# A change to a kernel

A Trainium2 kernel in raw Bass. Each change is traced through the code before it is run; then its result is given, and at the end why.

## The inputs

From the reference program:

~~~python
kernel_name = 'mk_hybrid_d1_jaxref_r4_9c7f5c'
~~~

The reference program's inputs, by name, type and shape:

~~~text
L0_attn_a_x: float32 [2, 1024, 512]
L0_attn_a_Wq: float32 [512, 512]
L0_attn_a_bq: float32 [512]
L0_attn_a_Wk: float32 [512, 512]
L0_attn_a_bk: float32 [512]
L0_attn_a_Wv: float32 [512, 512]
L0_attn_a_bv: float32 [512]
L0_attn_a_Wbeta: float32 [512, 4]
L0_attn_a_bbeta: float32 [4]
L0_attn_a_Walpha: float32 [512, 4]
L0_attn_a_balpha: float32 [4]
L0_attn_b_W_q: float32 [512, 512]
L0_attn_b_W_k: float32 [512, 512]
L0_attn_b_W_v: float32 [512, 512]
L0_attn_b_W_o: float32 [512, 512]
L0_ffn_wq_gate: int32 [1408, 512]
L0_ffn_s_gate: float32 [1408]
L0_ffn_wq_up: int32 [1408, 512]
L0_ffn_s_up: float32 [1408]
L0_ffn_wq_down: int32 [512, 1408]
L0_ffn_s_down: float32 [512]
~~~

## The kernel

This version passes the check below. Parts that the changes do not touch are left out, as marked.

~~~python
from contextlib import ExitStack
import concourse.bass as bass
from concourse import mybir
F32 = mybir.dt.float32
F32R = mybir.dt.float32r
BF16 = mybir.dt.bfloat16
F16 = mybir.dt.float16
I32 = mybir.dt.int32
ALU = mybir.AluOpType
ACT = mybir.ActivationFunctionType
AX = mybir.AxisListType
P = 128
BATCHES = 2
TOKENS = 2048
D = 512
KT = D // P
HEADS = D // P
AB = 2 * HEADS
HID = 1408
JT = HID // P
GT = 4
GROUP = GT * P
BT = 2 * GT
BTOK = BT * P
# ... lines 25 to 72 left out
def hybrid_layer_kernel(nc, x, wq, wk, wv, w_ab, bq, bk, bv, b_ab,
                        wqT, wkT, wvT, wo, gateT, s_gate, upT, s_up, downT, s_down, out):
    base = (nc.sbuf_base + 63) // 64 * 64
    def at(name, offset, cols, dtype=F32):
        return nc.alloc_sbuf_tensor_at(name, [P, cols], dtype, offset=base + offset)
    xres = at("xres", 0, 16 * D)
# ... lines 79 to 81 left out
    Z = 77824
    xq = at("xq", Z, 5120, F16)
    xt_hi = at("xt_hi", 77824, KT * BTOK, F32R)
    xt_lo = at("xt_lo", 94208, KT * BTOK, F32R)
    XB = (32768 + 16 * HID, Z + 16384)
    xb_hi = [at(f"xb_hi{b}", XB[b], KT * BTOK, F16) for b in range(2)]
    xb_lo = [at(f"xb_lo{b}", XB[b] + 8192, KT * BTOK, F16) for b in range(2)]
# ... lines 89 to 95 left out
    sd_rows = at("sd_rows", CONST + 512, D)
# ... lines 97 to 100 left out
    wd_scale = at("wd_scale", W2 + 61312, JT)
    wd_bias = at("wd_bias", W2 + 61376, JT)
    xn = at("xn", CONST + 2560, 2 * D)
    sg_col = at("sg_col", CONST + 6656, JT)
    su_col = at("su_col", CONST + 6720, JT)
    sg_xs = at("sg_xs", CONST + 7168, JT)
    su_c = at("su_c", CONST + 7232, JT)
# ... lines 108 to 172 left out
    p2 = at("p2", Z + 121344, JT)
    p2_inv = at("p2_inv", Z + 121408, JT)
    pow_mask = at("pow_mask", Z + 121472, JT, I32)
    hid_hi = at("hid_hi", Z + 16384, JT * BTOK, F16)
    hid_lo = at("hid_lo", Z + 38912, JT * BTOK, F16)
# ... lines 178 to 187 left out
    yt = at("yt", Z + 81920, 2 * D)
    y_low = [at("y_low0", Z + 102400, D), at("y_low1", Z + 69632, D)]
# ... lines 190 to 203 left out
    v_hi = at("v_hi", Z + 49152, BT * D, F16)
    v_lo = at("v_lo", Z + 57344, BT * D, F16)
# ... lines 206 to 211 left out
    probs = [at("probs0", Z + 77824, BTOK), at("probs1", Z + 81920, BTOK)]
    turned_hi = [at(f"turned_hi{b}", (Z + 45056, Z + 6144)[b], BTOK, F16) for b in range(2)]
    turned_lo = [at(f"turned_lo{b}", (Z + 47104, Z + 8192)[b], BTOK, F16) for b in range(2)]
    cla_dram = nc.dram_tensor("cla_dram", [4 * 4 * HEADS, P], F32, kind="Internal").ap()
    psum = nc.alloc_psum_tensor("psum", [P, 8 * 512], F32)
    def bank(i, n=1):
        return psum[:, i * 512:(i + n) * 512]
    def sem(name):
        return nc.alloc_semaphore(name)
    filled = [sem(f"psum_filled{i}") for i in range(8)]
    drained = [sem(f"psum_drained{i}") for i in range(8)]
    x_in = [sem(f"x_in{t}") for t in range(GT)]
# ... lines 224 to 242 left out
    x_out = sem("x_out")
# ... lines 244 to 288 left out
    x_34_lo = sem("x_34_lo")
    silu1_done = sem("silu1_done")
    silu2_done = sem("silu2_done")
    hid2_done = sem("hid2_done")
    hid1_hi_done = sem("hid1_hi_done")
    hid2_hi_done = sem("hid2_hi_done")
    hid1_rest = sem("hid1_rest")
    hid2_rest = sem("hid2_rest")
    hid1_lo_done = sem("hid1_lo_done")
    hid2_lo_done = sem("hid2_lo_done")
    y_low_done = sem("y_low_done")
# ... lines 300 to 305 stand in the diff
    wqT_hi_done = sem("wqT_hi_done")
    vo_hi_done = sem("vo_hi_done")
    vo_split = sem("vo_split")
    mid_squared = sem("mid_squared")
    g_scale_done = sem("g_scale_done")
    v_scale_done = sem("v_scale_done")
    scales_step = sem("scales_step")
    mid_hi_done = sem("mid_hi_done")
    a2_hi_done = sem("a2_hi_done")
    a1_hi_done = sem("a1_hi_done")
    a1_lo_done = sem("a1_lo_done")
# ... lines 317 to 341 left out
    def prep_x(phase, b, l):
        if phase == "start":
            tile = l
        elif l < 4:
            tile = b * BT + 4 + l
        else:
            tile = (1 - b) * BT + l - 4
        return xres[:, tile * D:(tile + 1) * D]
# ... lines 350 to 372 left out
    def x_row(q, l):
        tile = SET_BATCH[q] * BT + l // 2 + 4 * (l % 2)
        return xres[:, tile * D:(tile + 1) * D]
    def four_cols(t, first, width, i):
        return t[:, first:first + 4 * width].rearrange("p (k n) -> p k n", k=4)[:, :, i * P:(i + 1) * P]
    def x_ab(q, i, low):
        if q in (B0, B1):
            return four_cols((xb_hi, xb_lo)[low][q - B0], 0, BTOK, i)
        return four_cols(xf, (AB_HI, AB_LO)[low] * GROUP, GROUP, i)
    def x_12(q, i, low):
        if q in (B0, B1):
            return four_cols((xs_hi, xs_lo)[low][q - B0], 0, GROUP, i)
        return four_cols(xf, (T12_HI, T12_LO)[low] * GROUP, GROUP, i)
# ... lines 386 to 389 left out
    def x_2(q, i, low):
        if q in (B0, B1):
            return four_cols((xb_hi, xb_lo)[low][q - B0], 0, BTOK, 4 + i)
        return x_pair(xq, 8, i) if low else x_pair(xf, B2_HI, i)
    def x_2_cols(q):
        return slice(0, 4 * P) if q in (B0, B1) else slice(2 * P, 4 * P)
# ... lines 396 to 404 left out
    def x_operand(piece, k, low):
        if piece in (1, 2):
            block = (AB_LO if low else AB_HI) + 2 * (piece - 1) + k
        elif piece in (5, 6):
            block = (T12_LO if low else T12_HI) + 2 * (piece - 5) + k
        elif piece == 3 and not low:
            block = B2_HI + k
        elif piece in (7, 4) and not low:
# ... lines 413 to 423 left out
    def alpha(j, i):
        return j % 2, 4 * (j // 2) + i
    def beta_use(j):
        return 2, j
    def delta(j, i):
        return 3 + j % 2, 2 * (j // 2) + i
    def down_hi(t):
        return (5, t // 2) if t % 2 == 0 else (7, t // 2)
    def down_lo(t):
        return (6, t // 2) if t % 2 == 0 else (2, JT + t // 2)
    def w_down(j):
# ... lines 435 to 440 stand in the diff
        return 8 * blk + t + 1
    def pT(b, i):
        if i < 3:
            return tuple(t[b][:, :].rearrange("p (g n) -> p g n", g=2) for t in (turned_hi, turned_lo))
        if (b, i) in ((1, BT - 1), (1, BT - 2)):
            c = BTOK * (BT - 1 - i)
            return tuple(t[:, c:c + BTOK].rearrange("p (g n) -> p g n", g=2) for t in (s_hi, s_lo))
        return tuple(t[b][:, :].rearrange("p (k n) -> p k n", k=KT)[:, 0:2, GROUP:BTOK] for t in (xb_hi, xb_lo))
    def pT_tile(t, k):
        return t[:, k // 4, (k % 4) * P:(k % 4 + 1) * P]
    V_USE = ((4, 0), (5, 0), (6, 0), (7, 1))
# ... lines 452 to 478 left out
    def right_operand(piece, k, b):
        if piece in (1, 2, 3):
            c = (k if piece == 1 else k + 2) * BTOK + (GROUP if piece == 3 else 0)
# ... lines 482 to 487 left out
    def turn_use(b, i):
        return (4, 16) if (b, i) == (1, BT - 1) else (2, i)
    class Use:
# ... lines 491 to 494 left out
        def free(self, use):
            self.eng.wait_ge(drained[use[0]], self.value(use))
        def full(self, use):
            self.eng.wait_ge(filled[use[0]], self.value(use))
        def read_out(self, use):
            self.eng.wait_ge(drained[use[0]], self.value(use) + 1)
    block = nc.Block()
    def cols(t, i, n=D):
        return t[:, i * n:(i + 1) * n]
    with block as blk:
        @blk.sync
        def _(sp):
            for i in range(8):
                sp.sem_inc(drained[i], 1)
            xv = x.rearrange("(g t p) d -> g p t d", p=P, t=GT)
            xs = [xres[:, g * GT * D:(g + 1) * GT * D].rearrange("p (t d) -> p t d", d=D) for g in range(4)]
            def weights(dst, src, s):
                sp.dma_start(dst.rearrange("p (k n) -> p k n", k=src.shape[0] // P),
                             src.rearrange("(k p) n -> p k n", p=P)).then_inc(s, 16)
            for t in range(GT):
                sp.dma_start(xres[:, t * D:(t + 1) * D], x[t * P:(t + 1) * P, :]).then_inc(x_in[t], 16)
            sp.wait_ge(wab_zero, 1)
            raw = wab_raw[:, :].rearrange("p (k n) -> p k n", k=KT)
            sp.dma_start(raw[:, :, 0:2 * AB], w_ab.rearrange("(k p) n -> p k n", p=P)).then_inc(wab_in, 16)
# ... lines 519 to 521 left out
            sp.dma_start(bk_rows[:, :], bk.partition_broadcast(P)).then_inc(rows_in, 16)
            sp.dma_start(bv_rows[:, :], bv.partition_broadcast(P)).then_inc(rows_in, 16)
            sp.dma_start(ab_bias[:, :], b_ab.partition_broadcast(P)).then_inc(rows_in, 16)
            sp.dma_start(bq_col[:, :], bq).then_inc(rows_in, 16)
            for g in range(1, 4):
                sp.dma_start(xs[g], xv[g]).then_inc(x_rest_in, 16)
            sp.dma_start(sg_col[:, :], s_gate).then_inc(cols_in, 16)
            sp.dma_start(su_col[:, :], s_up).then_inc(cols_in, 16)
            def cla_to_dram(b, s):
                g = 2 * b + s
                sp.wait_ge(cla_rows_done, g + 1)
                sp.dma_start(cla_dram[16 * g:16 * g + 16, :], cla_rows[0:16, :]).then_inc(cla_out, 16)
                sp.wait_ge(cla_out, 16 * (g + 1))
            def cla_to_all(b, s, c):
                n = 8 * b + 4 * s + c
                if n > 1:
                    sp.wait_ge(decay_done, n - 1)
                sp.dma_start(cla_wide[n % 2][:, :].rearrange("p (h d) -> p h d", h=HEADS),
# ... lines 540 to 549 left out
            sp.wait_ge(gu_ready, 4)
# ... lines 551 to 558 left out
            use = Use(sp, "A", 1)
            for h in (2, 3):
                use.full(a_job(1, 3 + h))
            weights(qk_raw[:, 0:KT * D], wqT, wqT_in)
            for c in (2, 3):
                cla_to_all(1, 1, c)
            use.full(k_job(1, 3))
            weights(qk_raw[:, KT * D:2 * KT * D], wkT, wkT_in)
            use.full(v_job(1, 3))
            weights(wvT_raw[:, :], wvT, wvT_in)
            for k in range(KT):
                sp.dma_start(wo_raw[k][:, :], wo[k * P:(k + 1) * P, :]).then_inc(wo_in, 16)
            use.read_out((7, 7))
            sp.dma_start(sd_rows[:, :], s_down.partition_broadcast(P)).then_inc(sd_in, 16)
            for v_use in V_USE:
                Use(sp, "mid", 0).full(v_use)
# ... lines 575 to 585 stand in the diff
                pool.wait_ge(ln_var_done, ln_n("A", b, l) + 1)
                r = l % 4
                nc.gpsimd.tensor_tensor(ln_rstd[:, r:r + 1], ln_var[:, r:r + 1], minus_half[:, 0:1],
                                        ALU.pow).then_inc(ln_rstd_done, 1)
            def x_rstd(q, *rows):
                for l in rows:
                    pool.wait_ge(ln_var_done, ln_n("X", q, l) + 1)
                    nc.gpsimd.tensor_tensor(xrstd[:, l:l + 1], xvar[:, l:l + 1], minus_half[:, 0:1],
                                            ALU.pow).then_inc(ln_rstd_done, 1)
            def x_sums(q, i):
# ... lines 596 to 634 left out
            low, raw = (w[:, :].rearrange("p (k n) -> p k n", k=KT)[:, :, AB:2 * AB] for w in (wab, wab_raw))
            nc.gpsimd.tensor_tensor(low, raw, low.bitcast(F32), ALU.subtract).then_inc(wab_lo_done, 1)
# ... lines 637 to 641 left out
            for b in range(BATCHES):
                def scale_k(s, c):
# ... lines 644 to 654 left out
                    nc.gpsimd.tensor_tensor(kscale[:, r:r + 4], kscale[:, r:r + 4],
                                            beta[:, 16 * s + 4 * c:16 * s + 4 * c + 4],
                                            ALU.mult).then_inc(kscale_step, 1)
                    pool.wait_ge(kscale_step, n * 3 + 3)
                    kv = cols(kn, c % 2).rearrange("p (h d) -> p h d", h=HEADS)
                    nc.gpsimd.tensor_tensor(kv, kv, kscale[:, r:r + 4].unsqueeze(2).broadcast_to([P, HEADS, P]),
                                            ALU.mult).then_inc(k_scaled, 1)
# ... lines 662 to 668 left out
                def weight_k(s, c):
# ... lines 670 to 672 left out
                    nc.gpsimd.tensor_tensor(kw[:, :].rearrange("p (h d) -> p h d", h=HEADS), kv,
                                            dv.broadcast_to([P, HEADS, P]), ALU.mult).then_inc(kw_ready, 1)
# ... lines 675 to 700 left out
            def ffn(phase, b):
                blk = BLOCK[phase, b]
                u = Use(pool, phase, b)
                def hid_second(j):
                    n = JT * blk + j
# ... lines 706 to 709 left out
                    nc.gpsimd.tensor_tensor(hid2[:, :], up2[:, :], gate2[:, :], ALU.mult).then_inc(hid2_done, 1)
                def rest(hid, hi_done, rest_done, j, half):
                    pool.wait_ge(hi_done, JT * blk + j + 1)
                    nc.gpsimd.tensor_tensor(hid[:, :], hid[:, :], hid_part(hid_hi, j, half),
                                            ALU.subtract).then_inc(rest_done, 1)
                for j in range(JT + 2):
# ... lines 716 to 718 left out
                    if 0 < j < JT + 1:
                        rest(hid1, hid1_hi_done, hid1_rest, j - 1, 0)
                    if blk == 0 and j == 0:
                        Use(pool, "mid", 0).read_out((3, 1))
                        nc.gpsimd.tensor_tensor(v_scale[:, :], v_mean[:, :], minus_half[:, 0:1],
                                                ALU.pow).then_inc(v_scale_done, 1)
                    if blk == 0 and 2 <= j < 5:
                        for d in {2: (1, 3), 3: (5, 7), 4: (9,)}[j]:
                            pool.wait_ge(wd_scaled, 2)
                            pool.wait_ge(da_in if d < 6 else db_in, 16)
                            nc.gpsimd.tensor_scalar(w_down(d), codes_down(d), -ZERO_POINT, wd_scale[:, d:d + 1],
                                                    ALU.add, ALU.mult).then_inc(wd_ready_pool, 1)
                    if blk < 3 and j in (3, 5, 7, 9):
# ... lines 732 to 737 stand in the diff
                                                ALU.mult).then_inc(y_low_scaled, 1)
                        pool.wait_ge(y_low_scaled, t + 1)
                        nc.gpsimd.tensor_tensor(y_low[t % 2][:, :], y_low[t % 2][:, :],
                                                xres[:, (BT + t) * D:(BT + t + 1) * D],
                                                ALU.add).then_inc(y_scaled, 1)
                        continue
                    u.read_out(down_hi(t))
                    if n == 0:
                        pool.wait_ge(sd_in, 16)
                    nc.gpsimd.tensor_tensor(cols(yt, t % 2), cols(yt, t % 2), sd_rows[:, :],
                                            ALU.mult).then_inc(y_scaled, 1)
# ... lines 749 to 811 left out
        def _(act):
            def split_hi(phase, b, l):
                use = prep_use(phase, l)
                Use(act, phase, b).full(use)
# ... lines 816 to 818 left out
            def x_copy(q, i):
                phase, b, first, _ = x_banks(q, i)
                n = 4 * q + i
                Use(act, phase, b).full(first)
# ... lines 823 to 826 left out
            def x_row_highs(q, i):
                phase, b, first, second = x_banks(q, i)
                v = X_PLACE[q]
                Use(act, phase, b).full(second)
# ... lines 831 to 863 left out
            for b in range(BATCHES):
                u = Use(act, "A", b)
                def logits_row(s):
                    use = a_job(s, 0)
                    u.full(use)
# ... lines 869 to 885 left out
                def q_out(s, h):
                    use = a_job(s, 3 + h)
                    u.full(use)
                    nc.scalar.activation(qT[:, h * GROUP:(h + 1) * GROUP], bank(use[0]), ACT.Identity,
                                         bias=bq_col[:, h:h + 1]).then_inc(drained[use[0]], 1)
                def gate_decays(s):
                    g = 2 * b + s
                    u.full((3, 6 * s + 1))
# ... lines 894 to 900 left out
                def kT_out(s, c):
                    use = (3, 6 * s + 2 + c)
                    u.full(use)
                    nc.scalar.activation(kT[:, :], bank(3), ACT.Copy).then_inc(drained[3], 1)
                def decay_out(s, c):
# ... lines 906 to 909 left out
                    elif b > 0:
                        Use(act, "A", 0).read_out((5, 2 * BT - 2))
# ... lines 912 to 963 left out
            def ffn(phase, b, extra):
                blk = BLOCK[phase, b]
                u = Use(act, phase, b)
                def first_sum(j):
                    u.full(alpha(j, 0))
# ... lines 969 to 990 left out
                def low(hid, rest_done, lo_done, j, half):
                    act.wait_ge(rest_done, JT * blk + j + 1)
# ... lines 993 to 1008 left out
                for t in range(BT):
                    u.full(down_lo(t))
                    if t > 1:
                        if blk == 3:
                            act.wait_ge(x_updated, updates(blk, t - 2))
                        else:
                            u.read_out(down_hi(t - 2))
                    nc.scalar.activation(y_low[t % 2][:, :], bank(down_lo(t)[0]), ACT.Copy,
                                         scale=1.0 / LO).then_inc(drained[down_lo(t)[0]], 1)
# ... lines 1018 to 1197 left out
        def _(dve):
            def stats(b, l):
# ... lines 1200 to 1204 left out
                nc.vector.tensor_scalar(ln_var[:, r:r + 1], ln_mv[:, 2 * r + 1:2 * r + 2], LN_EPS, None,
                                        ALU.add).then_inc(ln_var_done, 1)
            def normalise(phase, b, l):
                r = l % 4
                dve.wait_ge(ln_rstd_done, ln_n(phase, b, l) + 1)
                nc.vector.tensor_scalar(cols(xn, l % 2), prep_x(phase, b, l), ln_mv[:, 2 * r:2 * r + 1],
                                        ln_rstd[:, r:r + 1], ALU.subtract, ALU.mult).then_inc(ln_xn_done, 1)
# ... lines 1212 to 1216 left out
            def x_stats(q, l):
# ... lines 1218 to 1222 left out
                nc.vector.tensor_scalar(xvar[:, l:l + 1], xmv[:, 2 * l + 1:2 * l + 2], LN_EPS, XS ** -2,
                                        ALU.add, ALU.mult).then_inc(ln_var_done, 1)
            def x_normalise(q, i):
                for l in (2 * i, 2 * i + 1):
                    dve.wait_ge(ln_rstd_done, ln_n("X", q, l) + 1)
                    nc.vector.tensor_scalar(cols(xn, l % 2), x_row(q, l), xmv[:, 2 * l:2 * l + 1],
                                            xrstd[:, l:l + 1], ALU.subtract, ALU.mult).then_inc(ln_xn_done, 1)
# ... lines 1230 to 1255 left out
            def stats_pair(l):
                for r in (l, l + 1):
                    dve.wait_ge(x_in[r], 16)
                    nc.vector.bn_stats(ln_bn[:, 6 * r:6 * r + 6], xres[:, r * D:(r + 1) * D]).then_inc(ln_bn_done, 1)
# ... lines 1260 to 1264 left out
                nc.vector.tensor_scalar(ln_var[:, l:l + 2], var, LN_EPS, None, ALU.add).then_inc(ln_var_done, 2)
# ... lines 1266 to 1284 left out
            nc.vector.tensor_tensor(cols(kn, 0), bank(first_k[0]), bk_rows[:, :],
                                    ALU.add).then_inc(drained[first_k[0]], 1)
# ... lines 1287 to 1292 left out
            for b in range(BATCHES):
# ... lines 1294 to 1298 left out
                def k_out(s, c):
                    use = k_job(s, c)
                    u.full(use)
                    nc.vector.tensor_tensor(cols(kn, c % 2), bank(use[0]), bk_rows[:, :],
                                            ALU.add).then_inc(drained[use[0]], 1)
                def v_out(s, c):
                    use = v_job(s, c)
                    u.full(use)
                    nc.vector.tensor_tensor(cols(vn, c % 2), bank(use[0]), bv_rows[:, :],
                                            ALU.add).then_inc(drained[use[0]], 1)
                def gate_a(s):
# ... lines 1310 to 1312 left out
                    nc.vector.tensor_tensor(z3, parts[:, :, 0:AB], ab_bias[:, :].unsqueeze(1).broadcast_to([P, 4, AB]),
                                            ALU.add).then_inc(z_half, 1)
                    dve.wait_ge(z_half, b * 2 + (s + 1))
                    nc.vector.tensor_tensor(z3, parts[:, :, AB:2 * AB], z3, ALU.add).then_inc(drained[3], 1)
# ... lines 1317 to 1322 left out
                def gate_b(s):
                    g = b * 16 + 8 * s
                    dve.wait_ge(gate_act, b * 6 + (3 * s + 1))
                    nc.vector.tensor_scalar(g_u[:, :], g_e[:, :], 1.0, None, ALU.add).then_inc(gate_dve, 1)
# ... lines 1327 to 1329 left out
                    nc.vector.tensor_scalar(g_a[:, :], g_r[:, 0:16], 1e-6, None, ALU.add).then_inc(gate_dve, 1)
# ... lines 1331 to 1333 left out
                    nc.vector.tensor_tensor(g_c2[:, :], g_c[:, :], g_r[:, 16:32], ALU.mult).then_inc(gate_dve, 1)
# ... lines 1335 to 1338 left out
                def gate_c(s):
                    g = b * 16 + 8 * s
                    o = slice(16 * s, 16 * s + 16)
                    dve.wait_ge(gate_act, b * 6 + (3 * s + 3))
                    dve.wait_ge(gate_dve, g + 7)
                    nc.vector.tensor_tensor(beta[:, o], g_zm[:, :], g_lb[:, :], ALU.add).then_inc(gate_dve, 1)
                def attn_out(s, c):
                    n = 4 * s + c
                    u.full((5, 2 * n))
                    dve.wait_ge(decay_done, b * 8 + (n + 1))
                    nc.vector.tensor_tensor(attnT[:, :], bank(5), decay[:, :], ALU.mult).then_inc(drained[5], 1)
                def state_out(s, c):
                    n = 4 * s + c
                    u.free((5, 2 * n + 1))
                    u.full((5, 2 * n + 1))
# ... lines 1354 to 1356 left out
                    for h in range(HEADS):
                        i = 32 * s + 16 + 4 * c + h
                        hs = slice(h * P, (h + 1) * P)
                        last = nc.vector.scalar_tensor_tensor(out=state[:, hs], in0=state[:, hs],
                                                              scalar=decays[:, i:i + 1], in1=bank(5)[:, hs],
                                                              op0=ALU.mult, op1=ALU.add)
                    last.then_inc(drained[5], 1)
                def y_state(s, c):
                    n = 4 * s + c
                    if n > 0:
                        u.full((6, n - 1))
                        for h in range(HEADS):
                            i = 32 * s + 4 * c + h
                            xs = xres[:, bass.ds(row0 + (n * D + h * P), P)]
                            last = nc.vector.scalar_tensor_tensor(out=xs, in0=bank(6)[:, h * P:(h + 1) * P],
                                                                  scalar=decays[:, i:i + 1], in1=xs,
                                                                  op0=ALU.mult, op1=ALU.add)
                        last.then_inc(drained[6], 1)
                def y_own(s, c):
# ... lines 1376 to 1378 left out
                    u.full((7, n))
                    xs = xres[:, bass.ds(row0 + n * D, D)]
                    nc.vector.tensor_tensor(xs, xs, bank(7), ALU.add).then_inc(drained[7], 1)
                def gate_up_weights(s, c):
                    for k in G_STEPS.get((b, s, c), ()):
                        dve.wait_ge(g_in, 16)
                        nc.vector.tensor_scalar(cols(w_gu, k, HID), cols(codes_gu, k, HID), -ZERO_POINT,
                                                None, ALU.add).then_inc(gu_ready, 1)
                    for k in U_STEPS.get((b, s, c), ()):
                        dve.wait_ge(u_in, 16)
                        if k < 2:
                            nc.vector.scalar_tensor_tensor(out=cols(w_gu, 4 + k, HID), in0=cols(codes_gu, k, HID),
                                                           scalar=-2 * ZERO_POINT, in1=cols(codes_gu, 2 + k, HID),
                                                           op0=ALU.add, op1=ALU.add).then_inc(gu_ready, 1)
                        else:
                            nc.vector.tensor_scalar(cols(w_gu, 4 + k, HID), cols(codes_gu, k, HID), -ZERO_POINT,
                                                    None, ALU.add).then_inc(gu_ready, 1)
# ... lines 1396 to 1479 left out
            def ffn(phase, b, extra):
                blk = BLOCK[phase, b]
                u = Use(dve, phase, b)
                def gate_first(j):
                    u.read_out(alpha(j, 0))
                    u.full(beta_use(j))
                    if j > 1:
                        u.read_out(alpha(j - 2, 3))
                    nc.vector.tensor_tensor(cols(gate1, j % 2), bank(2), acc1[:, :], ALU.add).then_inc(drained[2], 1)
                def up_second(j):
                    n = JT * blk + j
                    u.read_out(alpha(j, 2))
                    u.full(delta(j, 0))
                    if n > 0:
                        dve.wait_ge(hid2_done, n)
                    nc.vector.scalar_tensor_tensor(out=up2[:, :], in0=bank(3 + j % 2), scalar=su_c[:, j:j + 1],
                                                   in1=acc3[:, :], op0=ALU.mult,
                                                   op1=ALU.add).then_inc(drained[3 + j % 2], 1)
                def gate_second(j):
                    n = JT * blk + j
                    u.read_out(alpha(j, 1))
                    u.full(delta(j, 1))
                    if n > 0:
                        dve.wait_ge(hid2_done, n)
                    nc.vector.tensor_tensor(gate2[:, :], bank(3 + j % 2), cols(acc2, j % 2),
                                            ALU.add).then_inc(drained[3 + j % 2], 1)
                def hid_first(j):
                    n = JT * blk + j
                    u.full(alpha(j, 3))
# ... lines 1509 to 1511 left out
                    nc.vector.scalar_tensor_tensor(out=hid1[:, :], in0=bank(j % 2), scalar=su_c[:, j:j + 1],
                                                   in1=cols(gate1, j % 2), op0=ALU.mult,
                                                   op1=ALU.mult).then_inc(drained[j % 2], 1)
                def high(hid, hi_done, j, half):
# ... lines 1516 to 1518 left out
                    nc.vector.tensor_scalar(hid_part(hid_hi, j, half), hid[:, :], ROUND, -ROUND,
                                            ALU.add, ALU.add).then_inc(hi_done, 1)
                def add_y(blk, t):
                    dve.wait_ge(y_scaled, BT * blk + t + 1)
                    xs = xres[:, (blk % 2 * BT + t) * D:(blk % 2 * BT + t + 1) * D]
                    nc.vector.tensor_tensor(xs, xs, cols(yt, t % 2), ALU.add).then_inc(x_updated, 1)
                for j in range(JT + 2):
                    if 1 < j:
                        gate_second(j - 2)
                    if blk < 3 and 1 < j < 10:
                        if blk == 1 and j == 2:
                            dve.wait_ge(x_updated, updates(0, 7))
                        x_stats(NEXT_SET[blk], j - 2)
                    if b == 1 and j == 0:
                        Use(dve, phase, 0).read_out(down_hi(BT - 1))
                    if j < JT:
                        gate_first(j)
                    if b == 1 and j == 0:
                        x_34_low(BLOCK_SET[blk], 3)
                        add_y(blk - 1, BT - 1)
                    if j == JT:
                        up_second(j - 1)
                    if 1 < j:
                        dve.wait_ge(hid2_done, JT * blk + j - 1)
                        high(hid2, hid2_hi_done, j - 2, 1)
                    if 0 < j < JT:
                        up_second(j - 1)
                    if 0 < j < JT + 1:
                        hid_first(j - 1)
                        u.read_out(alpha(j - 1, 3))
                        high(hid1, hid1_hi_done, j - 1, 0)
                    extra(j)
                if blk < 3:
                    x_normalise(NEXT_SET[blk], 0)
                def x_after(t):
                    if blk < 3 and t in X_AFTER:
                        i = X_AFTER.index(t)
# ... lines 1556 to 1563 stand in the diff
                            dve.wait_ge(x_updated, n - 1)
                        nc.vector.tensor_tensor(cols(yt, t % 2), bank(down_hi(t)[0]), sd_rows[:, :],
                                                ALU.mult).then_inc(drained[down_hi(t)[0]], 1)
                        u.read_out(down_hi(t))
                        dve.wait_ge(y_scaled, n + 1)
                        xs = xres[:, (BT + t) * D:(BT + t + 1) * D]
                        nc.vector.tensor_tensor(xs, y_low[t % 2][:, :], cols(yt, t % 2),
                                                ALU.add).then_inc(x_updated, 1)
                        continue
                    u.full(down_hi(t))
                    u.read_out(down_lo(t))
                    if n > 1:
                        dve.wait_ge(x_updated, n - 1)
                    nc.vector.tensor_tensor(cols(yt, t % 2), bank(down_hi(t)[0]), y_low[t % 2][:, :],
                                            ALU.add).then_inc(drained[down_hi(t)[0]], 1)
                    if t > 0:
                        add_y(blk, t - 1)
                    if blk < 3 and t - 1 in X_AFTER and (t < BT - 1 or blk == 1):
                        x_34_low(NEXT_SET[blk], X_AFTER.index(t - 1))
                    x_after(t)
                if blk == 1:
                    add_y(blk, BT - 1)
            um = Use(dve, "mid", 0)
            def mean_square(use, ssq_mean):
                um.full(use)
                nc.vector.tensor_scalar(ssq_mean[:, :], bank(use[0])[:, 0:1], NORM ** -2, 1e-36,
                                        ALU.mult, ALU.max).then_inc(drained[use[0]], 1)
            def scaled_lo(use, lo, hi, i, scale, n):
                dve.wait_ge(mid_hi_done, n + 1)
                nc.vector.scalar_tensor_tensor(out=cols(lo, i), in0=bank(use[0]), scalar=scale[:, 0:1],
                                               in1=cols(hi, i), op0=ALU.mult,
# ... lines 1595 to 1605 left out
            nc.vector.tensor_tensor(p2[:, :], sg_col[:, :], su_col[:, :], ALU.mult).then_inc(p2_step, 1)
# ... lines 1607 to 1612 left out
            nc.vector.tensor_scalar(wd_scale[:, :], p2[:, :], 1.0 / HS, None, ALU.mult).then_inc(wd_scaled, 1)
            nc.vector.tensor_scalar(wd_bias[:, :], p2[:, :], -ZERO_POINT / HS, None, ALU.mult).then_inc(wd_scaled, 1)
            dve.wait_ge(p2_step, 5)
            nc.vector.scalar_tensor_tensor(out=su_c[:, :], in0=su_col[:, :], scalar=HS / XS, in1=p2_inv[:, :],
                                           op0=ALU.mult, op1=ALU.mult).then_inc(su_scaled, 1)
# ... lines 1618 to 1622 left out
            nc.vector.tensor_scalar(s_scale[:, :], g_inv[:, :], SCALE / (QDOWN * XS * XS), None,
                                    ALU.mult).then_inc(scales_step, 1)
            nc.vector.tensor_scalar(s_minus[:, :], g_inv[:, :], -SCALE / (QDOWN * XS * XS), None,
                                    ALU.mult).then_inc(scales_step, 1)
# ... lines 1627 to 1630 left out
            def in_first_block(j):
                if j == 0:
                    mean_square((3, 1), v_mean)
                    dve.wait_ge(v_scale_done, 1)
                    nc.vector.tensor_scalar(o_scale[:, :], v_scale[:, :], PS * XS * DOWN, None,
                                            ALU.mult).then_inc(scales_step, 1)
# ... lines 1637 to 1641 left out
            dve.wait_ge(x_updated, updates(1, 7))
            def query_parts(b, s, c):
# ... lines 1644 to 1653 left out
                nc.vector.scalar_tensor_tensor(out=part(0), in0=rows_of(q, 1), scalar=QDOWN, in1=rows_of(af[:, :], 1),
                                               op0=ALU.mult, op1=ALU.add).then_inc(s1_done, 1)
# ... lines 1656 to 1658 left out
                nc.vector.scalar_tensor_tensor(out=part(3), in0=rows_of(q, 0), scalar=QDOWN, in1=part(1),
                                               op0=ALU.mult, op1=ALU.subtract).then_inc(s4_done, 1)
                nc.vector.scalar_tensor_tensor(out=cols(a2_lo, c), in0=q, scalar=QDOWN, in1=cols(a2_hi, c),
                                               op0=ALU.mult, op1=ALU.subtract).then_inc(drained[job % 2], 1)
            for b in range(BATCHES):
                row0 = b * (BT * D)
                u = Use(dve, "B", b)
                q = B1 if b == 0 else F2
                def v_low(i):
                    n = v_use(b, i)[0]
                    dve.wait_ge(v_hi_done, b * 8 + (i + 1))
                    nc.vector.scalar_tensor_tensor(out=cols(v_lo, i), in0=bank(n), scalar=DOWN, in1=cols(v_hi, i),
                                                   op0=ALU.mult, op1=ALU.subtract).then_inc(drained[n], 1)
                def part_add(piece, p):
                    u.full(score_use(piece, p))
# ... lines 1674 to 1683 left out
                    nc.vector.tensor_tensor(x, bank(5), x, ALU.add).then_inc(drained[5], 1)
                def row_max(i):
                    r, p = slice(i % 4, i % 4 + 1), i // 2
# ... lines 1687 to 1694 left out
                    nc.vector.tensor_scalar(nmax[:, r], smax[:, r], s_minus[:, 0:1], None,
                                            ALU.mult).then_inc(nmax_done, 1)
                def pT_low(i):
                    use = turn_use(b, i)
                    dve.wait_ge(pT_hi_done, b * 8 + (i + 1))
                    nc.vector.scalar_tensor_tensor(out=pT(b, i)[1],
                                                   in0=bank(use[0], 2).rearrange("p (g n) -> p g n", g=2), scalar=PS,
                                                   in1=pT(b, i)[0], op0=ALU.mult,
                                                   op1=ALU.subtract).then_inc(drained[use[0]], 1)
                def out_add(i):
                    r = slice(i % 4, i % 4 + 1)
                    dve.wait_ge(probs_done, b * 8 + (i + 1))
                    nc.vector.tensor_scalar(den[:, r], rowsum[:, r], o_scale[:, 0:1], None,
                                            ALU.mult).then_inc(den_done, 1)
# ... lines 1709 to 1711 left out
                    u.full(out_use(b, i))
                    xs = xres[:, bass.ds(row0 + i * D, D)]
                    nc.vector.scalar_tensor_tensor(out=xs, in0=bank(6 + i % 2), scalar=rden[:, r], in1=xs,
                                                   op0=ALU.mult, op1=ALU.add).then_inc(drained[6 + i % 2], 1)
# ... lines 1716 to 1718 left out
                else:
                    Use(dve, "B", 0).read_out(out_use(0, BT - 2))
                    Use(dve, "B", 0).read_out(out_use(0, BT - 1))
# ... lines 1722 to 1787 left out
        def _(pe):
            def mm(out, lhsT, rhs, start, stop):
                return nc.tensor.matmul(out, lhsT, rhs, start=start, stop=stop)
            def product(out, left, right, first=0, end=KT, order=tuple(range(KT))):
                for k in order[first:end]:
                    (rh, rl), (lh, ll) = right(k), left(k)
                    mm(out, lh, rh, k == order[0], False)
                    mm(out, lh, rl, False, False)
                    last = mm(out, ll, rh, False, k == order[-1])
# ... lines 1797 to 1814 left out
            def turn_tile(phase, b, l):
                use = prep_use(phase, l)
                pe.wait_ge(ln_xn_done, ln_n(phase, b, l) + 1)
                Use(pe, phase, b).free(use)
# ... lines 1819 to 1821 left out
                last.then_inc(filled[use[0]], 1)
            def turn_x(blk, i, half):
# ... lines 1824 to 1826 left out
                Use(pe, phase, b).free(use)
# ... lines 1828 to 1830 left out
                last.then_inc(filled[use[0]], 1)
            def xt(k, col, n):
                return pair(xt_hi, xt_lo, k * BTOK + col, n)
            def warm_up(times):
                for _ in range(times):
                    mm(bank(0), ident_b[:, :], mask_b[:, :], True, True)
# ... lines 1837 to 1841 left out
            for b in range(BATCHES):
                u = Use(pe, "A", b)
                if b == 1:
                    u.free((2, 0))
                    u.free((4, 0))
                def logits(s):
                    use = a_job(s, 0)
                    pe.wait_ge(wab_lo_done, 1)
                    u.free(use)
                    if (b, s) == (0, 0):
                        pe.wait_ge(xt_hi_done, 4)
                        for k in range(KT):
                            mm(bank(use[0]), cols(wab, k, P), xt(k, 0, GROUP)[0], k == 0, False)
                        for l in range(4):
                            Use(pe, "start", 0).read_out(prep_use("start", l))
                        for k in range(KT):
                            last = mm(bank(use[0]), cols(wab, k, P), xt(k, 0, GROUP)[1], False, k == KT - 1)
                        last.then_inc(filled[use[0]], 1)
                        return
                    for k in range(KT):
                        xh, xl = xt(k, s * GROUP, GROUP)
                        mm(bank(use[0]), cols(wab, k, P), xh, k == 0, False)
                        last = mm(bank(use[0]), cols(wab, k, P), xl, False, k == KT - 1)
                    last.then_inc(filled[use[0]], 1)
                def logits_turned(s):
                    u.read_out(a_job(s, 0))
                    u.free((3, 6 * s))
# ... lines 1869 to 1871 left out
                    last.then_inc(filled[3], 1)
                def k_rows(s, c, first=0, end=KT, batch=b):
                    use = k_job(s, c)
                    if first == 0:
                        Use(pe, "A", batch).free(use)
                    last = product(bank(use[0]), lambda k: xt(k, s * GROUP + c * P, P), wk_rows, first, end, (0, 1, 3, 2))
                    if end == KT:
                        last.then_inc(filled[use[0]], 1)
                def v_rows(s, c):
                    use = v_job(s, c)
                    u.free(use)
                    product(bank(use[0]), lambda k: xt(k, s * GROUP + c * P, P), wv_rows).then_inc(filled[use[0]], 1)
                def q_cols(s, h):
                    use = a_job(s, 3 + h)
                    u.free(use)
                    product(bank(use[0]), lambda k: wq_cols(k, h), lambda k: xt(k, s * GROUP, GROUP),
                            order=(2, 3, 0, 1)).then_inc(filled[use[0]], 1)
                def log_sums(s):
                    pe.wait_ge(gate_act, b * 6 + (3 * s + 2))
                    u.free((3, 6 * s + 1))
                    mm(bank(3)[:, 0:16], tri[:, :], g_la[:, :], True, True)
                    mm(bank(3)[:, 16:32], ones[:, :], g_la[:, :], True, True)
                    mm(bank(3)[0:16, 32:32 + P], g_la[:, :], tri[:, :], True, True).then_inc(filled[3], 1)
                def k_turned(s, c):
                    pe.wait_ge(k_scaled, b * 8 + (4 * s + c + 1))
                    u.free((3, 6 * s + 2 + c))
# ... lines 1898 to 1900 left out
                    last.then_inc(filled[3], 1)
                def scores(s, c):
# ... lines 1903 to 1907 left out
                    u.free((5, 2 * n))
                    for h in range(HEADS):
                        last = mm(bank(5)[:, h * P:(h + 1) * P], kT[:, h * P:(h + 1) * P],
                                  qT[:, h * GROUP + c * P:h * GROUP + (c + 1) * P], True, True)
                    last.then_inc(filled[5], 1)
                def core(s, c):
                    n = 4 * s + c
                    if n > 0:
                        u.free((6, n - 1))
                        for h in range(HEADS):
                            last = mm(bank(6)[:, h * P:(h + 1) * P], qT[:, h * GROUP + c * P:h * GROUP + (c + 1) * P],
                                      state[:, h * P:(h + 1) * P], True, True)
                        last.then_inc(filled[6], 1)
                    u.read_out((5, 2 * n))
                    u.read_out(v_job(s, c))
                    u.free((7, n))
                    for h in range(HEADS):
                        last = mm(bank(7)[:, h * P:(h + 1) * P], attnT[:, h * P:(h + 1) * P],
                                  vn[:, (c % 2) * D + h * P:(c % 2) * D + (h + 1) * P], True, True)
                    last.then_inc(filled[7], 1)
                    if n == BT - 1:
                        return
                    pe.wait_ge(kw_ready, b * 7 + (n + 1))
                    for h in range(HEADS):
                        last = mm(bank(5)[:, h * P:(h + 1) * P], kw[:, h * P:(h + 1) * P],
                                  vn[:, (c % 2) * D + h * P:(c % 2) * D + (h + 1) * P], True, True)
                    last.then_inc(filled[5], 1)
# ... lines 1935 to 1948 left out
                for s in range(2):
                    for c in range(4):
# ... lines 1951 to 1953 left out
                        elif s == 0:
                            u.free((2, 2))
                            u.free((4, 2))
# ... lines 1957 to 1984 left out
            def ffn(phase, b):
# ... lines 1986 to 1990 left out
                def part(piece, j, use, start):
# ... lines 1992 to 2001 left out
                    u.free(use)
# ... lines 2003 to 2005 left out
                                         stop=False, skip_group_check=not start)
                        last = nc.tensor.matmul(bank(use[0]), w, x_operand(piece, k, True), start=False,
                                                stop=k == 1, skip_group_check=not start)
                    last.then_inc(filled[use[0]], 1)
                def down(t, use, hid, js):
                    for j in js:
                        if j == 0:
                            u.free(use)
                        pe.wait_ge((hid1_lo_done, hid2_lo_done)[t // 4], JT * blk + j + 1)
                        o = j * BTOK + t * P
# ... lines 2016 to 2021 stand in the diff
                    if blk == 0 and j == 0:
                        sum_squares((3, 1), v_ssq, 2 * KT)
                    if j > 0:
                        part(7, j - 1, alpha(j - 1, 2), False)
                    part(6, j, alpha(j, 1), False)
                    if j > 0:
                        part(4, j - 1, alpha(j - 1, 3), False)
                    part(5, j, delta(j, 0), True)
                    if j > 0:
                        part(3, j - 1, delta(j - 1, 1), False)
                j = JT - 1
# ... lines 2033 to 2036 left out
                    pe.wait_ge(wd_ready_pool, 5)
                down(0, down_lo(0), hid_lo, most)
                part(4, j, alpha(j, 3), False)
                part(3, j, delta(j, 1), False)
                down(0, down_hi(0), hid_hi, most)
                down(1, down_lo(1), hid_lo, most)
                down(1, down_hi(1), hid_hi, most)
                for t in range(2):
                    down(t, down_lo(t), hid_lo, (j,))
                    down(t, down_hi(t), hid_hi, (j,))
# ... lines 2047 to 2053 stand in the diff
            um = Use(pe, "mid", 0)
            def sum_squares(use, ssq, n):
                pe.wait_ge(mid_squared, n)
                um.free(use)
                for i in range(KT):
                    last = mm(bank(use[0])[:, 0:1], ones[:, :], ssq[:, i:i + 1], i == 0, i == KT - 1)
                last.then_inc(filled[use[0]], 1)
            def key_rows(k):
                pe.wait_ge(wk_split, k + 1)
                return pair(qk_hi, qk_lo, (KT + k) * D, D)
            def out_rows(k):
# ... lines 2065 to 2067 left out
            for i in range(KT):
                um.free((i, 0))
                product(bank(i), lambda k: pair(qk_hi, qk_lo, k * D + i * P, P), key_rows).then_inc(filled[i], 1)
            for i in range(KT):
                um.free(V_USE[i])
                product(bank(V_USE[i][0]), lambda k: pair(wvT_hi, wvT_lo, k * D + i * P, P),
                        out_rows).then_inc(filled[V_USE[i][0]], 1)
# ... lines 2075 to 2081 left out
            def query(b, s, n):
# ... lines 2083 to 2087 left out
                Use(pe, "B", q_stage(b, s)).free((job % 2, job // 2))
                product(bank(job % 2), lambda k: pair(g_hi, g_lo, k * D + n * P, P),
                        lambda k: pair(xb_hi[b], xb_lo[b], k * BTOK + s * GROUP, GROUP)).then_inc(filled[job % 2], 1)
            for b in range(BATCHES):
                u = Use(pe, "B", b)
                def values(i):
# ... lines 2094 to 2098 left out
                    u.free(use)
                    product(bank(use[0]), lambda k: pair(xb_hi[b], xb_lo[b], k * BTOK + i * P, P),
                            lambda k: (cols(wvo_hi, k), cols(wvo_lo, k))).then_inc(filled[use[0]], 1)
                def score(piece, p):
# ... lines 2103 to 2115 left out
                    u.free(use)
                    for k in range(2):
                        (lh, ll), (rh, rl) = left_operand(piece, k, p % 2), right_operand(piece, k, b)
                        for j, (l, r) in enumerate(((lh, rh), (lh, rl), (ll, rh))):
                            last = nc.tensor.matmul(bank(use[0]), l, r, start=start and k == 0 and j == 0,
                                                    stop=k == 1 and j == 2, skip_group_check=not start)
                    last.then_inc(filled[use[0]], 1)
                def turn_probs(i):
                    use = turn_use(b, i)
                    pe.wait_ge(probs_done, b * 8 + (i + 1))
                    u.free(use)
                    if use[0] == 4:
                        u.free((5, 12))
                    for t in range(BT):
                        last = nc.tensor.transpose(bank(use[0], 2)[:, t * P:(t + 1) * P],
                                                   probs[i % 2][:, t * P:(t + 1) * P], ident[:, :])
                    last.then_inc(filled[use[0]], 1)
                def attend(i, t0=0, t1=BT):
# ... lines 2134 to 2137 left out
                    if t0 == 0:
                        u.read_out(turn_use(b, i))
                        u.free(use)
                    ph, pl = pT(b, i)
                    for t in range(t0, t1):
                        vh, vl = cols(v_hi, t), cols(v_lo, t)
                        mm(bank(use[0]), pT_tile(ph, t), vh, t == 0, False)
                        mm(bank(use[0]), pT_tile(ph, t), vl, False, False)
                        last = mm(bank(use[0]), pT_tile(pl, t), vh, False, t == BT - 1)
                    if t1 == BT:
                        last.then_inc(filled[use[0]], 1)
# ... lines 2149 to 2239 left out
~~~

## The check

Each version is built for the chip and then run in the instruction-level simulator with its race detector on. The run must end, and the outputs must be finite and agree with the reference within bounds. A version can fail by a data race, a semaphore race, a deadlock, NaN or inf, wrong values, a read of memory that it has not written, or a refusal by the build. The simulator fills memory that was never written with NaN and refuses most reads of bytes that still belong to an earlier tile.

## Change 1, to the kernel above

~~~diff
--- before.py
+++ after.py
@@ -300,6 +300,8 @@
     y_scaled = sem("y_scaled")
     y_low_scaled = sem("y_low_scaled")
     x_updated = sem("x_updated")
+    last_low = sem("last_low")
+    last_hi = sem("last_hi")
     wq_split = sem("wq_split")
     wk_hi_done = sem("wk_hi_done")
     wk_split = sem("wk_split")
@@ -435,6 +437,9 @@
         return wd_a[:, j * D:(j + 1) * D] if j < 5 else wd_b[:, (j - 5) * D:(j - 4) * D]
     def codes_down(j):
         return codes_da[:, j * D:(j + 1) * D] if j < 6 else codes_db[:, (j - 6) * D:(j - 5) * D]
+    LAST = BT - 1
+    HALVES = (slice(0, D // 2), slice(D // 2, D))
+    LAST_HI = (down_hi(LAST), (down_hi(LAST)[0], down_hi(LAST)[1] + 1))
     def hid_part(t, j, half):
         return t[:, j * BTOK + half * GROUP:j * BTOK + (half + 1) * GROUP]
     def updates(blk, t):
@@ -575,11 +580,15 @@
             weights(codes_da[:, :], downT[0:6 * P, :], da_in)
             weights(codes_db[:, :], downT[6 * P:JT * P, :], db_in)
             for b in range(BATCHES):
-                for t in range(BT):
+                for t in range(BT - b):
                     sp.wait_ge(x_updated, updates(2 + b, t))
                     n = b * BT + t
                     sp.dma_start(out[n * P:(n + 1) * P, :], xres[:, n * D:(n + 1) * D]).then_inc(x_out, 16)
-            sp.wait_ge(x_out, 4 * GT * 16)
+            n = BT + LAST
+            for i, c in enumerate(HALVES):
+                sp.wait_ge(x_updated, updates(3, LAST) + i)
+                sp.dma_start(out[n * P:(n + 1) * P, c], cols(xres, n)[:, c]).then_inc(x_out, 16)
+            sp.wait_ge(x_out, (4 * GT + 1) * 16)
         @blk.gpsimd
         def _(pool):
             def rstd(b, l):
@@ -732,6 +741,14 @@
                         x_rstd(NEXT_SET[blk], j - 3, j - 2)
                 for t in range(BT):
                     n = BT * blk + t
+                    if blk == 3 and t == LAST:
+                        low, c = y_low[t % 2], HALVES[1]
+                        u.read_out(down_lo(t))
+                        nc.gpsimd.tensor_tensor(low[:, c], low[:, c], sd_rows[:, c], ALU.mult).then_inc(y_low_scaled, 1)
+                        pool.wait_ge(y_low_scaled, t + 1)
+                        nc.gpsimd.tensor_tensor(low[:, c], low[:, c], cols(xres, BT + t)[:, c],
+                                                ALU.add).then_inc(y_scaled, 1)
+                        continue
                     if blk == 3:
                         u.read_out(down_lo(t))
                         nc.gpsimd.tensor_tensor(y_low[t % 2][:, :], y_low[t % 2][:, :], sd_rows[:, :],
@@ -1556,8 +1573,31 @@
                         x_second(NEXT_SET[blk], i)
                         if i < 3:
                             x_normalise(NEXT_SET[blk], i + 1)
+                def last_rows():
+                    low, xs = y_low[LAST % 2], cols(xres, BT + LAST)
+                    a, c = HALVES
+                    dve.wait_ge(x_updated, updates(blk, LAST - 1))
+                    u.read_out(down_lo(LAST))
+                    nc.vector.tensor_tensor(low[:, a], low[:, a], sd_rows[:, a], ALU.mult).then_inc(last_low, 1)
+                    dve.wait_ge(last_low, 1)
+                    nc.vector.tensor_tensor(low[:, a], low[:, a], xs[:, a], ALU.add).then_inc(last_low, 1)
+                    for i in range(2):
+                        c, use = HALVES[i], LAST_HI[i]
+                        u.full(use)
+                        nc.vector.tensor_tensor(cols(yt, LAST % 2)[:, c], bank(use[0])[:, c], sd_rows[:, c],
+                                                ALU.mult).then_inc(last_hi, 1)
+                        dve.wait_ge(last_hi, i + 1)
+                        if i == 0:
+                            dve.wait_ge(last_low, 2)
+                        else:
+                            dve.wait_ge(y_scaled, BT * blk + LAST + 1)
+                        nc.vector.tensor_tensor(xs[:, c], low[:, c], cols(yt, LAST % 2)[:, c],
+                                                ALU.add).then_inc(x_updated, 1)
                 for t in range(BT):
                     n = BT * blk + t
+                    if blk == 3 and t == LAST:
+                        last_rows()
+                        continue
                     if blk == 3:
                         u.full(down_hi(t))
                         if t > 1:
@@ -2016,6 +2056,13 @@
                         last = mm(bank(use[0]), hid[:, o:o + P], w_down(j), j == 0, j == JT - 1)
                     if js[-1] == JT - 1:
                         last.then_inc(filled[use[0]], 1)
+                def last_halves():
+                    u.free(LAST_HI[0])
+                    for c, use in zip(HALVES, LAST_HI):
+                        for j in range(JT):
+                            o = j * BTOK + LAST * P
+                            last = mm(bank(use[0])[:, c], hid_hi[:, o:o + P], w_down(j)[:, c], j == 0, j == JT - 1)
+                        last.then_inc(filled[use[0]], 1)
                 for j in range(JT):
                     part(1, j, alpha(j, 0), True)
                     part(2, j, beta_use(j), True)
@@ -2047,7 +2094,10 @@
                 for t in range(1, BT):
                     if t > 1:
                         down(t, down_lo(t), hid_lo, range(JT))
-                        down(t, down_hi(t), hid_hi, range(JT))
+                        if (blk, t) == (3, LAST):
+                            last_halves()
+                        else:
+                            down(t, down_hi(t), hid_hi, range(JT))
                     if blk < 3 and t in X_AFTER:
                         turn_x(NEXT_SET[blk], X_AFTER.index(t), 0)
                         turn_x(NEXT_SET[blk], X_AFTER.index(t), 1)
~~~

### Trace

1. The diff, hunk by hunk.
- Two semaphores, `last_low` and `last_hi`.
- `LAST = 7`, `HALVES` = columns 0:256 and 256:512, `LAST_HI = ((7,3),(7,4))`, since `down_hi(7)` is `(7, 7 // 2)`.
- SP: tiles of batch 1 stop at t=6. Tile 15 leaves in two column halves, and the final `x_out` wait becomes 17*16.
- Pool: at blk 3, t=7 it handles only columns 256:512 of `y_low[1]`.
- DVE: `last_rows()` handles columns 0:256 of `y_low[1]`, then two multiplies out of bank 7 and two adds into `xres` tile 15.
- PE: `last_halves()` makes two accumulation groups of 11 matmuls each, N=256, both in bank 7.
- PE: the call site replaces `down(7, down_hi(7), ...)` at blk 3.

2. Do the output counts match? `updates(blk, t)` returns `8 * blk + t + 1`, so `updates(3,6)` = 31 and `updates(3,7)` = 32. The DVE adds one to `x_updated` after each half: 32, then 33. SP waits for 32 and 33. DMA increments are 8 + 7 + 2 = 17, each 16, which equals `(4 * GT + 1) * 16` = 272. Slice `cols(xres, 15)[:, c]` is the tile that `out[15*P:16*P, c]` needs. While the first DMA reads columns 0:256, the DVE writes 256:512, so those bytes are disjoint.

3. Pool half. `u.read_out(down_lo(7))` waits for bank 2's ACT copy into `y_low[1]`. The multiply raises `y_low_scaled` to 8, since t=0..6 gave 7, and the wait is `t + 1` = 8. The add raises `y_scaled` to 8*3+8 = 32. The DVE's wait `BT * blk + LAST + 1` is 32. All operands are in SBUF, which Pool may access. The values agree.

4. DVE low half. Is `y_low[1]` written before the DVE reads it? `u.read_out(down_lo(LAST))` orders it after ACT's copy. `last_low` goes 1, then 2. The multiply is waited for before the add, and the add before use through `dve.wait_ge(last_low, 2)`. Pool touches columns 256:512 and the DVE 0:256 of the same tile, with no shared bytes. `sd_rows` was already being read on the DVE at earlier t, and it is constant by then.

5. Is `yt` half 1 reused too soon? Its last reader was the t=5 final add. `dve.wait_ge(x_updated, 31)` lies after it. Each half's multiply increments `last_hi` and the following wait is `i + 1`, so 1 and 2. The same-engine read after write, which the Trainium skill's VectorE page says needs a semaphore, has one.

6. PE operands. `last_halves` has no wait on `hid2_lo_done`, while `down` does. The call before it is `down(7, down_lo(7), hid_lo, range(JT))`, which waits for `hid2_lo_done` for each j up to 10. The low part comes after `rest`, and `rest` waits for `hi_done`, so `hid_hi` is complete. Each N=256 fp32 output is 1024 bytes, inside one 2 KiB bank.

7. Accumulation bits. The second group's j=0 matmul has start set, which clears the written bits of the whole bank 7. Does that damage half 0? Its group has finished with stop at j=10, and the data are not cleared, only the bits. No later matmul adds to columns 0:256, so the values survive.

8. Bank 7 ordering. `u.free(LAST_HI[0])` waits for the drain of `(7,2)`, the t=5 use. Group 0 writes bank 7 columns 0:256, and its 11th matmul increments `filled[7]`. The loop then goes directly to group 1, `bank(7)[:, 256:512]`, j=0, with no `free` between them. The DVE meanwhile stands at `u.full((7,3))`. Once that increment arrives it runs `tensor_tensor(cols(yt,1)[:, 0:256], bank(7)[:, 0:256], sd_rows[:, 0:256], mult)`. Its read covers all 128 partitions of bank 7, and the PE is writing all 128 partitions of bank 7.

9. Does any line order those two? The multiply increments `last_hi`, and nobody on PE waits for `last_hi`. `last_rows` never increments `drained[7]`. The PE waits on `hid1_lo_done`/`hid2_lo_done` come before `last_halves` and are long satisfied. So neither the read of half 0 nor the matmuls of half 1 precede the other by any semaphore.

10. Do disjoint columns save it? The Trainium skill's PSUM page says a TensorE write and a VectorE read on one bank and 32-partition quadrant at once raise a collision, also at disjoint columns, and that the guard must be by bank and quadrant. In time, 11 matmuls of 256 columns take about 11 * 109 ns = 1.2 us warm. The DVE read starts right as they begin, unless the DVE is late. The DVE's prior work (`last_low` steps) depends on bank 2's drain, which happens while PE runs group 0, so it is probably waiting already. Overlap is the usual case. The second read, after `u.full((7,4))`, has no later PE write to bank 7 and is safe.

11. Could the missing `drained[7]` increment hang something? Block 3 is the last one. ACT at blk 3 waits for `x_updated` at t-2, not for `down_hi`. Pool's `u.read_out(down_hi(t))` is reached only for blk < 3. No printed line waits for it after t=7. The body of `Use.value` is left out; by its use elsewhere it adds the index, so `(7,4)` is one above `(7,3)`, and PE increments `filled[7]` twice in order. No deadlock appears.

12. Weighing: counts, SBUF hazards and flags close. One fault stands. PE writes half 1 of bank 7 while the DVE reads half 0 of the same bank, and nothing orders them. The numbers would come out right if a checker looked only at bytes, which is the remaining route to a pass. With bank conflicts counted, the forecast is that the race detector reports the unordered PE write and DVE read on PSUM bank 7.

Verdict before the run: it fails with a data race (chance of passing: 22 in 100).

### Result

The version failed with a data race.

~~~text
PsumBankConflict: PSUM bank conflict (core 0): DVE READ(psum) and the earlier PE WRITE(psum) both use PSUM bank 7, partitions 0-31, and nothing orders them: the earlier instruction is PE instruction #4495 and engine DVE is only synchronized with PE instructions through #4484.
Prior Instruction I-12500 :  PE Matmult out=[dt.float32@psum_set+3840:[[4096, 128], [1, 256]]] in=[dt.bfloat16@wd_b_153_set+2816:[[3072, 128], [1, 256]], dt.float16@hid_hi_157_set+11136:[[11264, 128], [1, 128]]] start_tensor_calc=False stop_tensor_calc=True tile_size=(128, 128) tile_position=(0, 0)  update:S[psum_filled7]++1
Current Instruction I-5973 : DVE TensorTensor wait:S[psum_filled7]>=43 out=[dt.float32@yt_169_set+512:[[1024, 128], [1, 256]]] in=[dt.float32@psum_set+3584:[[4096, 128], [1, 256]], dt.float32@sd_rows_73_set:[[512, 128], [1, 256]]] op=AluOpType.mult  update:S[last_hi]++1
~~~

## Trying a fix

Steps 8 and 9 found it: PE #4484 ends half 0 and raises `psum_filled7` to 43. PE #4495 (I-12500) ends half 1 at 3840, unordered against DVE I-5973 reading 3584. Separate banks keep the overlap: bank 6, last drained for `down_lo(6)`, needs its own `free`.

~~~diff
--- before.py
+++ after.py
@@ -440,5 +440,5 @@
     LAST = BT - 1
     HALVES = (slice(0, D // 2), slice(D // 2, D))
-    LAST_HI = (down_hi(LAST), (down_hi(LAST)[0], down_hi(LAST)[1] + 1))
+    LAST_HI = (down_hi(LAST), (down_lo(LAST - 1)[0], down_lo(LAST - 1)[1] + 1))
     def hid_part(t, j, half):
         return t[:, j * BTOK + half * GROUP:j * BTOK + (half + 1) * GROUP]
@@ -2058,6 +2058,6 @@
                         last.then_inc(filled[use[0]], 1)
                 def last_halves():
-                    u.free(LAST_HI[0])
                     for c, use in zip(HALVES, LAST_HI):
+                        u.free(use)
                         for j in range(JT):
                             o = j * BTOK + LAST * P
~~~

Half 1 now goes to `(6, 4)`, after ACT's copy of `(6, 3)`, while the DVE reads half 0 from bank 7. Both engines take bank and count from `LAST_HI`, so they agree. ACT's copy needs only the update of t=4, so no wait cycle forms. The risk is the left-out `Use.value`, which likely adds the index to a per-block base, and a second fault that the first one hid. Chance of passing: 88 in 100.

The patched version passed the check.

The run confirms that half 1 in bank 6, behind its own `u.free(use)`, leaves the DVE read of bank 7 in order; the patched version was not run on a chip. This cures the fault and keeps the overlap of the halves. It gives up only half 1's freedom from ACT's bank 6 copy. That copy does not need "only the update of t=4": `u.full(down_lo(t))` also waits for the PE. Bank 5 with `(5, 4)` looks like another place, after the DVE's read of `(5, 3)`; it was not run.

## Why change 1 failed

The deciding rule is in the Trainium skill's PSUM page: guard by bank and quadrant, since disjoint columns still collide. Before the change, one group filled bank 7 for the last tile, and `filled[7]` rose only after its last matmul, with no later PE write there.

By the same page, overlap on a chip raises `PSUM_COLLISION` with status 1004, and the colliding reads mostly return wrong data. The chip case is not run.

The trace in hindsight. Steps 8 to 10 decided it, and they hold: no `free` between the groups, no PE wait for `last_hi`, and the bank and quadrant rule against the disjoint columns. The first result settles the doubt in step 12, since the checker does count bank conflicts between disjoint columns. Step 11 rested on the left-out `Use.value`, read from its use elsewhere; the patched version's `(6, 4)` rests on the same reading, and its run ended without a deadlock. The overlap in step 10 is an estimate of timing, and the checker needs only the missing order.

To carry over. When one PSUM result is split into column halves so that a reader can start early, check that the second half's matmuls use a different bank from the one being read, or wait for that read. Disjoint columns of one bank and quadrant are not enough.
